# A change to a kernel

A Trainium2 kernel in Tile. Each change is traced through the code before it is run; then its result is given, and at the end why.

## The inputs

From the reference program:

~~~python
kernel_name = 'mk_conv_attn_hybrid_d4_conv_nhwc128_9c205d'
~~~

The reference program's inputs, by name, type and shape:

~~~text
x: float32 [8, 56, 56, 128]
L0_conv_w_in: float32 [128, 128]
L0_conv_b_in: float32 [128]
L0_conv_dw_w: float32 [128, 1, 3, 3]
L0_conv_dw_b: float32 [128]
L0_conv_bn_g: float32 [128]
L0_conv_bn_b: float32 [128]
L0_conv_bn_m: float32 [128]
L0_conv_bn_v: float32 [128]
L0_conv_w_off: float32 [128, 72]
L0_conv_b_off: float32 [72]
L0_conv_w_msk: float32 [128, 36]
L0_conv_b_msk: float32 [36]
L0_conv_w_out: float32 [128, 128]
L0_conv_b_out: float32 [128]
L0_conv_ln1_g: float32 [128]
L0_conv_ln1_b: float32 [128]
L0_conv_w_fc1: float32 [128, 512]
L0_conv_b_fc1: float32 [512]
L0_conv_w_fc2: float32 [512, 128]
L0_conv_b_fc2: float32 [128]
L0_conv_ln2_g: float32 [128]
L0_conv_ln2_b: float32 [128]
L0_conv_gamma1: float32 [128]
L0_conv_gamma2: float32 [128]
L2_attn_W_k: float32 [128, 128]
L2_attn_W_q: float32 [128, 128]
L2_attn_W_v: float32 [128, 128]
L2_attn_W_o: float32 [128, 128]
L2_ffn_gate_w: float32 [64, 128]
L2_ffn_gate_b: float32 [64]
L2_ffn_weight1: float32 [64, 129, 512]
L2_ffn_weight2: float32 [64, 513, 128]
L3_attn_w_in: float32 [384, 128]
L3_attn_w_out: float32 [128, 128]
L3_attn_b_out: float32 [128]
L3_attn_ln_w: float32 [128]
L3_ffn_gate_w: float32 [64, 128]
L3_ffn_gate_b: float32 [64]
L3_ffn_weight1: float32 [64, 129, 512]
L3_ffn_weight2: float32 [64, 513, 128]
~~~

## The kernel

This version passes the check below. Parts that the changes do not touch are left out, as marked.

~~~python
from contextlib import ExitStack
import concourse.bass as bass
import concourse.tile as tile
from concourse import mybir
from concourse._compat import with_exitstack
from concourse.masks import make_identity
F32 = mybir.dt.float32
I32 = mybir.dt.int32
AF = mybir.ActivationFunctionType
ALU = mybir.AluOpType
AX = mybir.AxisListType
PSUM = bass.MemoryType.PSUM
DRAM = bass.MemoryType.DRAM
NB, IH, IW, C = 8, 56, 56, 128
S = IH * IW
T = 112
NT = S // T
GT = 4
NG = NT // GT
QC = GT * T
# ... lines 21 to 36 left out
E, HID, EG = 64, 512, 4
# ... lines 38 to 40 left out
TG, NTT = 4, NB * S // 128
QB, NJ = 512, S // 512
REST = S - NJ * QB
# ... lines 44 to 92 left out
def transpose_group(nc, k, ps, tag, dst, src, copy):
    p = ps.tile([128, GT, T], F32, tag=tag, name="p_tr")
    for i in range(GT):
        nc.tensor.transpose(p[:, i, :], src[:, i, :], k.ident[:T, :T])
    copy(dst, p.rearrange("p a b -> p (a b)"))
def conv_layer(tc, k, x, w, z):
    nc = tc.nc
    n_batch = x.shape[0]
    with ExitStack() as ctx:
        cp = ctx.enter_context(tc.tile_pool(name="l0c", bufs=1))
        dp = ctx.enter_context(tc.tile_pool(name="l0d", bufs=1, space=DRAM))
# ... lines 104 to 115 left out
        q.w1 = cp.tile([C, R4], F32, name="w1")
        nc.sync.dma_start(q.w1, w["w_fc1"])
        q.w2 = cp.tile([C, 4, C], F32, name="w2")
        nc.sync.dma_start(q.w2, w["w_fc2"].rearrange("(f p) c -> p f c", p=128))
        q.b1 = col(nc, cp, w["b_fc1"], "b1")
        q.b_out = col(nc, cp, w["b_out"], "b_out")
        q.b2 = col(nc, cp, w["b_fc2"], "b2")
# ... lines 123 to 133 left out
        with ExitStack() as pre:
            ip = pre.enter_context(tc.tile_pool(name="l0i", bufs=1))
# ... lines 136 to 175 left out
            hp = pre.enter_context(tc.tile_pool(name="l0h", bufs=2))
# ... lines 177 to 345 left out
def sample_near(tc, k, q, n_batch):
    nc = tc.nc
    with ExitStack() as ctx:
        bp = ctx.enter_context(tc.tile_pool(name="snb", bufs=1))
        op = ctx.enter_context(tc.tile_pool(name="sno", bufs=1))
        xp = ctx.enter_context(tc.tile_pool(name="snx", bufs=3))
        hp = ctx.enter_context(tc.tile_pool(name="snh", bufs=1))
        rp = ctx.enter_context(tc.tile_pool(name="snr", bufs=2))
        wp = ctx.enter_context(tc.tile_pool(name="snw", bufs=2))
        ps = ctx.enter_context(tc.tile_pool(name="sns", bufs=4, space=PSUM))
        pst = ctx.enter_context(tc.tile_pool(name="snt", bufs=2, space=PSUM))
        psp = ctx.enter_context(tc.tile_pool(name="snp", bufs=2, space=PSUM))
        WS = KP * GRP + SW * GRP - (PX - 1) * GRP
# ... lines 359 to 365 left out
        def weights(n):
            nc.gpsimd.memset(windows[:, :, :, : 5 * GRP], 0.0)
            for r0 in range(0, PH, 2):
# ... lines 369 to 392 left out
                for p in range(NP):
                    i, j = p // 3, p % 3
                    pr = rp.tile([T, 2 * PX, 3, 3 * GRP], F32, name="pr")[:, : n_r * PX]
# ... lines 396 to 405 left out
        def turn(t):
            first = t * WS - (t // PX * SW + t % PX) * GRP
# ... lines 408 to 411 left out
            copy = nc.vector.tensor_copy if t % 3 == 2 else nc.scalar.copy
# ... lines 413 to 438 left out
        def finish(n, r, xt, zt):
            p = ps.tile([C, QC], F32, tag="m", name="p_y")
            nc.tensor.matmul(
                p,
                q.w_out,
                smp[:, r * GT : (r + 1) * GT].rearrange("p t a -> p (t a)"),
                start=True,
                stop=True,
            )
            yT = wp.tile([C, QC], F32, name="yT")
            nc.scalar.activation(yT, p, AF.Identity, bias=q.b_out)
            yield from mlp(tc, k, q, wp, ps, n, r, yT, xt, zt)
# ... lines 451 to 454 left out
        drain([weights(0)])
# ... lines 456 to 529 left out
    nc.scalar.activation(mT, p, AF.Identity, bias=q.b2)
# ... lines 531 to 538 left out
def sample_any(tc, k, q, x, n):
    nc = tc.nc
    with ExitStack() as ctx:
        bp = ctx.enter_context(tc.tile_pool(name="sab", bufs=1))
        wp = ctx.enter_context(tc.tile_pool(name="saw", bufs=1))
        ps = ctx.enter_context(tc.tile_pool(name="sap", bufs=6, space=PSUM))
        idx = bp.tile([T, NT, GP], I32, name="idx")
        wt = bp.tile([T, NT, GP, 4], F32, name="wt4")
        with tc.tile_pool(name="sac", bufs=1) as tp:
            corner_table(tc, k, q, x, n, tp, ps)
        with tc.tile_pool(name="saa", bufs=1) as tp:
# ... lines 550 to 590 left out
def corner_table(tc, k, q, x, n, bp, ps):
# ... lines 592 to 596 left out
    xp = bp.tile([C, XPAD], F32, name="xp")
# ... lines 598 to 616 left out
    for i in range(PT):
# ... lines 618 to 631 left out
        src = p.rearrange("p c (g d) -> p g c d", g=GRP)
# ... lines 633 to 653 left out
    py = bp.tile([T, 1], F32, name="py")
# ... lines 655 to 683 left out
    at = bp.tile([T, 2, NT, GP], F32, name="at")
# ... lines 685 to 724 left out
def whiten_layer(tc, k, z, y):
    nc = tc.nc
    n_half = -(-WCOLS // WSTEP) // 2
    first = (0, -WHALF % WSTEP)
# ... lines 729 to 731 left out
    with ExitStack() as ctx:
        bp = ctx.enter_context(tc.tile_pool(name="l1b", bufs=1))
        wp = ctx.enter_context(tc.tile_pool(name="l1w", bufs=3))
        sp = ctx.enter_context(tc.tile_pool(name="l1s", bufs=2))
        ps = ctx.enter_context(tc.tile_pool(name="l1p", bufs=3, space=PSUM))
# ... lines 737 to 749 left out
        for h in range(2):
            rows = slice(h * WB, (h + 1) * WB)
# ... lines 752 to 813 left out
        for _ in range(WITER):
# ... lines 815 to 834 left out
        for c in range(0, WHALF, WC):
# ... lines 836 to 848 left out
            for h in range(2):
                k_, off = divmod(h * WHALF + c, IW * C)
# ... lines 851 to 857 left out
def load_tokens(nc, dst, src):
    nc.sync.dma_start(dst, src.rearrange("(t p) c -> p t c", p=T))
# ... lines 860 to 875 left out
def attention_keys(tc, k, w, yv, kT_out, va_out, low, bias, small, sels):
    nc = tc.nc
    n_b = yv.shape[0]
    with ExitStack() as ctx:
        cp = ctx.enter_context(tc.tile_pool(name="akc", bufs=1))
        zero = cp.tile([128, S], F32, name="zero")
        nc.gpsimd.memset(zero, 0.0)
        for sel in sels:
            rows = sel.rearrange("(r s) o -> r (s o)", s=S)
            for a in range(0, n_b * E, 128):
                nc.scalar.dma_start(rows[a : a + 128], zero)
        bp = ctx.enter_context(tc.tile_pool(name="akb", bufs=2))
        ps = ctx.enter_context(tc.tile_pool(name="akp", bufs=6, space=PSUM))
        vas = []
        for i in range(2):
            va = cp.tile([128, 2, KT, 4, 32], F32, name=f"va{i}")
# ... lines 892 to 897 left out
        for n in range(n_b):
# ... lines 899 to 914 left out
            kT = bp.tile([128, 2, S], F32, name="kT", bufs=1)
# ... lines 916 to 931 left out
            va = vas[n % 2]
# ... lines 933 to 963 left out
        nc.vector.tensor_scalar(bias, low, 1.0, None, ALU.subtract)
# ... lines 965 to 969 left out
def first_rows(nc, pool):
    first = pool.tile([128, 2], F32, name="first")
    nc.gpsimd.memset(first[:E, :1], 0.0)
    nc.gpsimd.memset(first[E:, :1], float(S))
    nc.gpsimd.iota(
        first[:, 1:],
        pattern=[[0, 1]],
        base=0,
        channel_multiplier=S,
# ... lines 979 to 993 stand in the diff
    yield "any"
    idx = wp.tile([128, 8], mybir.dt.uint32, name="idx")
    nc.vector.max_index(idx, best, pr)
    ntop = wp.tile([128, 1], F32, name="ntop")
    nc.vector.tensor_scalar(ntop, best[:, :1], -1.0, None, ALU.mult)
    for _ in range(pause):
        yield "any"
    tots = wp.tile([128, parts], F32, name="tots")
    for i in range(parts):
        some = pr[:, i * n : (i + 1) * n]
        nc.scalar.activation(
            some, some, AF.Exp, bias=ntop, accum_out=tots[:, i : i + 1]
        )
        if pause:
            yield "any"
    vals = wp.tile([128, 8], F32, name="vals")
    nc.scalar.activation(vals, best, AF.Exp, bias=ntop)
    at = wp.tile([128, 2, 8], F32, name="at")
# ... lines 1012 to 1036 left out
        for _ in range(min(pause, 2)):
# ... lines 1038 to 1056 left out
    for _ in range(1 + pause):
# ... lines 1058 to 1060 left out
    for j in range(8):
# ... lines 1062 to 1069 left out
        if pause and j % 2:
            yield "any"
    nc.vector.tensor_reduce(pool, got.rearrange("p j c -> p c j"), AX.X, ALU.add)
    if pause:
        yield "any"
# ... lines 1075 to 1077 left out
    nc.vector.tensor_copy(x_out, p)
    if not pause:
        yield from spread_values()
# ... lines 1081 to 1098 stand in the diff
        psa = ctx.enter_context(tc.tile_pool(name="ata", bufs=1, space=PSUM))
# ... lines 1100 to 1105 stand in the diff
        for g in range(2):
            for j in range(4):
                a = 64 * g + DK * j
                nc.sync.dma_start(wo[32 * j : 32 * j + DK, g], w.wo[a : a + DK])
# ... lines 1110 to 1136 stand in the diff
                va.rearrange("p t j d -> p (t j d)"),
                va_in[n, g, :, c * QB : c * QB + tiles * 128],
            )
            keys[n, g, c] = kT, va
        def key_tile(n, g, t, j):
            kT = keys[n, g, t // 4][0]
            m = min(128, S - 128 * t)
            a = t % 4 * 128
            return kT[32 * j : 32 * j + 32, a : a + m]
# ... lines 1146 to 1148 left out
        def scores(b, i):
            kind, ts = b.steps[i]
            q = keys[b.n, b.g, b.j][0]
            width = q.shape[1]
            m = min(128, S - 128 * ts[0])
            ss = [pss.tile([128, 2, QB], F32, tag="s", name="p_s") for _ in range(2)]
            for u, t in enumerate(ts):
                for j in range(4):
# ... lines 1157 to 1159 left out
                        q[32 * j : 32 * j + 32],
                        start=True,
                        stop=True,
# ... lines 1163 to 1174 stand in the diff
                return
# ... lines 1176 to 1182 stand in the diff
                nc.vector.transpose(
                    x[:, :, a, 2 * h : 2 * h + 2].rearrange("p q h b f -> p (h b) q f"),
                    e.rearrange("p h (b q f) -> p (h b) q f", b=4, q=4),
# ... lines 1186 to 1192 stand in the diff
                if {u, v} == {2, 3}:
                    nc.gpsimd.tensor_copy(dst, src)
                else:
                    nc.sync.dma_start(dst, src)
            for u in range(4):
                r = slice(32 * u, 32 * u + 32)
                nc.gpsimd.tensor_copy(into[r, u], x[r, u])
        def weighted(b, i, av):
            kind, ts = b.steps[i]
            es = exps.pop((b, i))
            width = keys[b.n, b.g, b.j][0].shape[1]
            m = min(128, S - 128 * ts[0])
            for u, t in enumerate(ts):
                for j in range(4):
                    nc.tensor.matmul(
# ... lines 1208 to 1211 left out
                        stop=(i == len(b.steps) - 1 and u == len(ts) - 1),
                    )
        def transposed_sums(b, i):
            yt = turned.pop((b, i))
            p = psm.tile([128, QB], F32, tag="a", name="p_t")
            for c in range(4):
                if c == 2:
                    yield
                for j in range(4):
                    nc.tensor.matmul(
                        p[32 * j : 32 * j + 32, : QB // 2],
                        value_tile(b.n, b.g, 4 * b.j + c, j),
                        yt[:, :, :, j, c].rearrange("p q a f -> p a q f"),
                        start=(c == 0),
                        stop=(c == 3),
                    )
            add(b, i // 2, p[:, : QB // 2], [i % 2])
        def add(b, c, p, halves):
            if (b.n, b.g, c) not in accs:
                accs[b.n, b.g, c] = ap.tile([128, QB], F32, name="acc"), set()
            acc, begun = accs[b.n, b.g, c]
            some = begun & set(halves)
            assert some in (set(), set(halves))
            to = acc[:, halves[0] * (QB // 2) : (halves[-1] + 1) * (QB // 2)]
            if some:
                nc.vector.tensor_tensor(to, to, p, ALU.add)
            else:
                nc.vector.tensor_copy(to, p)
# ... lines 1240 to 1248 stand in the diff
                rows = slice(c * QB, c * QB + width)
# ... lines 1250 to 1256 stand in the diff
                nc.vector.transpose(x.rearrange("p b d -> p (b d)"), acc)
                r = wp.tile([128, QB // 32], F32, name="r")[:, : width // 32]
                nc.vector.reciprocal(r, x[:, :, DK])
# ... lines 1260 to 1266 left out
                yield "any"
                yield "any"
                yield "pe"
                p = psm.tile([128, 4, C], F32, tag="a", name="p_o")[:m, :nt]
                for i in range(nt):
                    nc.tensor.matmul(
                        p[:, i], acc[:, i * m : (i + 1) * m], wo[:, g], start=True, stop=True
                    )
                nc.vector.tensor_tensor(tg, tg, p, ALU.add)
# ... lines 1276 to 1282 stand in the diff
                st = wp.tile([128, 4, 6], F32, name="st")
                mv = wp.tile([128, 4, 2], F32, name="mv")
                for i in range(nt):
                    nc.vector.bn_stats(st[:m, i], tg[:, i])
# ... lines 1287 to 1291 left out
                yield "any"
                yield "any"
                yield "any"
# ... lines 1295 to 1297 left out
                yield "any"
                xn = wp.tile([128, 4, C], F32, tag="xn", name="xn")[:m, :nt]
                for i in range(nt):
                    nc.scalar.activation(
                        xn[:, i],
                        tg[:, i],
                        AF.Identity,
                        bias=ms[:, i : i + 1],
                        scale=rs[:, i : i + 1],
                    )
                yield "any"
                yield "pe"
                p = psm.tile([128, QB], F32, tag="a", name="p_xt")[:, :width]
# ... lines 1311 to 1314 left out
                xT = wp.tile([C, QB], F32, name="xT")[:, :width]
                nc.scalar.copy(xT, p)
                yield "any"
                yield "pe"
                e = slice(E * h, E * h + E)
# ... lines 1320 to 1333 stand in the diff
                return False
            used = wants[0] == "pe"
            try:
                wants[0] = next(later[0])
            except StopIteration:
                later.pop(0)
                wants[0] = "any"
            return used
        def ready(at):
            return pend and at - pend[0][0] >= LAG
        line = [(b, i) for b in steps for i in range(len(b.steps))]
        for c in (0, NJ, 1, 2):
            load(0, 0, c)
# ... lines 1347 to 1352 stand in the diff
            if in_part in (4, 8, 12):
                load(b.n, b.g, 3 + in_part // 4 - 1)
            if in_part in (64, 70, 76, 82) and (b.n, b.g) != parts[-1]:
                nxt = parts[parts.index((b.n, b.g)) + 1]
                load(*nxt, (0, NJ, 1, 2)[(in_part - 64) // 6])
# ... lines 1358 to 1360 left out
            want = later and wants[0] == "pe"
            if half:
                next(half.pop(), None)
                turn_taken = True
                go_on(False)
            elif ready(at) and not (turn_taken and want):
                half.append(transposed_sums(*pend.pop(0)[1]))
                next(half[0])
                go_on(False)
            else:
                turn_taken = False
                go_on(True)
            if i == 0:
                av = psa.tile([128, QB], F32, tag="av", name="av")
            weighted(b, i, av)
# ... lines 1376 to 1389 stand in the diff
            if ends and ends[0][0] <= at and not any(
# ... lines 1391 to 1431 stand in the diff
        nc.tensor.transpose(
            p[:, i].rearrange("p j d -> p (j d)"),
            av_sb[:, i * T : (i + 1) * T],
# ... lines 1435 to 1438 left out
    nc.vector.tensor_tensor(
        att[:, c * GT : (c + 1) * GT, 64 * g : 64 * g + 64].rearrange(
            "p i (j d) -> p i j d", j=4
        ),
        p[:, :, :, :DK],
        r.unsqueeze(3).to_broadcast([T, GT, 4, DK]),
        ALU.mult,
    )
def attention_any(tc, k, w, kT_in, va_in, att, g):
# ... lines 1448 to 1454 stand in the diff
        kT = bp.tile([128, S], F32, name="kT")
        nc.sync.dma_start(kT, kT_in)
        va = bp.tile([128, KT, 4, 32], F32, name="va")
        nc.sync.dma_start(va.rearrange("p t j d -> p (t j d)"), va_in)
        qT = bp.tile([128, S], F32, name="qT")
        nc.vector.tensor_scalar(qT, kT, w.one16, None, ALU.subtract)
        part = bp.tile([T, NT, 4, 4], F32, name="part")
        top = bp.tile([T, NT, 4, 32], F32, name="top")
        nc.gpsimd.memset(top, 0.0)
        n = S // 8
        for t in range(NT):
            for j in range(4):
                rows = slice(32 * j, 32 * j + DK)
                for c in range(4):
                    p = pss.tile([T, 2, 512], F32, tag="s", name="p_max")
                    for u in range(2):
                        a = (2 * c + u) * n
                        nc.tensor.matmul(
                            p[:, u, :n],
                            qT[rows, t * T : (t + 1) * T],
                            kT[rows, a : a + n],
# ... lines 1476 to 1498 left out
        for c in range(NG):
            av = psa.tile([128, QC], F32, tag="av", name="av")
            for t, m in key_tiles():
                for jj in range(2):
                    s = pss.tile([128, 2, 512], F32, tag="s", name="p_s")
                    for u in range(2):
                        rows = slice(32 * (2 * jj + u), 32 * (2 * jj + u) + 32)
# ... lines 1506 to 1528 left out
    nc.vector.tensor_reduce(top, pr, AX.X, ALU.max, negate=True)
    tot = wp.tile([E, 1], F32, name="tot")
    nc.scalar.activation(pr, pr, AF.Exp, bias=top, accum_out=tot)
# ... lines 1532 to 1537 left out
def route(tc, k, t_sb, gate_w, gate_b, pool_out, sel_out):
    nc = tc.nc
    with ExitStack() as ctx:
        bp = ctx.enter_context(tc.tile_pool(name="rtb", bufs=1))
        wp = ctx.enter_context(tc.tile_pool(name="rtw", bufs=2))
        ps = ctx.enter_context(tc.tile_pool(name="rtp", bufs=4, space=PSUM))
        ps1 = ctx.enter_context(tc.tile_pool(name="rtp1", bufs=1, space=PSUM))
        xn = bp.tile([T, NT, C], F32, name="xn")
        xT = bp.tile([C, S], F32, name="xT")
        norm_and_transpose(nc, k, wp, ps, "m", t_sb, xn, xT)
        pr = bp.tile([E, S], F32, name="pr")
        for c in range(NG):
            cols = slice(c * QC, (c + 1) * QC)
            p = ps.tile([E, QC], F32, tag="m", name="p_g")
            nc.tensor.matmul(p, gate_w, xT[:, cols], start=True, stop=True)
            nc.vector.tensor_scalar(pr[:, cols], p, gate_b, None, ALU.add)
        sel = bp.tile([E, S], F32, name="sel")
        select_tokens(nc, wp, pr, sel)
        nc.sync.dma_start(sel_out, sel)
        acc = ps1.tile([C, E], F32, name="acc")
        for g in range(NG):
            p = ps.tile([T, GT, E], F32, tag="m", name="p_sel")
            for i in range(GT):
                t = g * GT + i
                nc.tensor.transpose(
                    p[:, i], sel[:, t * T : (t + 1) * T], k.ident[:E, :E]
                )
            sT = wp.tile([T, GT, E], F32, name="sT")
            nc.scalar.copy(sT, p)
            for i in range(GT):
                t = g * GT + i
                nc.tensor.matmul(
                    acc, xn[:, t], sT[:, i], start=(t == 0), stop=(t == NT - 1)
                )
        out = wp.tile([C, E], F32, name="pooled")
        nc.vector.tensor_copy(out, acc)
        nc.sync.dma_start(pool_out, out)
def spread(tc, t_sb, sel_in, out_in):
    nc = tc.nc
    with ExitStack() as ctx:
        bp = ctx.enter_context(tc.tile_pool(name="spb", bufs=1))
        ps = ctx.enter_context(tc.tile_pool(name="spp", bufs=3, space=PSUM))
# ... lines 1580 to 1583 left out
        for g in range(NG):
# ... lines 1585 to 1590 left out
            tiles = slice(g * GT, (g + 1) * GT)
# ... lines 1592 to 1595 left out
        bp = ctx.enter_context(tc.tile_pool(name="lcb", bufs=1))
        wp = ctx.enter_context(tc.tile_pool(name="lcw", bufs=3))
        ps = ctx.enter_context(tc.tile_pool(name="lcp", bufs=4, space=PSUM))
# ... lines 1599 to 1633 left out
def context_weights(tc, k, w, pool, ctx_in, max_in):
    nc = tc.nc
    n_b = ctx_in.shape[0]
    cw = pool.tile([C, C], F32, name="cw")
    with ExitStack() as ctx:
        bp = ctx.enter_context(tc.tile_pool(name="cwb", bufs=1))
        ps = ctx.enter_context(tc.tile_pool(name="cwp", bufs=1, space=PSUM))
        parts = bp.tile([C, n_b, C + 1], F32, name="parts")
# ... lines 1642 to 1647 left out
        nc.scalar.activation(tops, tops, AF.Exp, bias=top)
# ... lines 1649 to 1671 left out
def linear_attention(tc, k, w, cw, t_sb, xT_in):
    nc = tc.nc
    G = GT * H3
    with ExitStack() as ctx:
        bp = ctx.enter_context(tc.tile_pool(name="lab", bufs=1))
        wp = ctx.enter_context(tc.tile_pool(name="law", bufs=3))
        ps = ctx.enter_context(tc.tile_pool(name="lap", bufs=6, space=PSUM))
# ... lines 1679 to 1681 left out
        for g in range(NG):
# ... lines 1683 to 1700 left out
            qT = wp.tile([C, QC], F32, name="qT")
# ... lines 1702 to 1720 left out
def pieces(lo, n):
    out = []
    while n:
        b, at = divmod(lo, S)
        m = min(n, S - at)
        out.append((b, at, m))
        lo, n = lo + m, n - m
    return out
def staggered(gens):
    flight = []
    for g in gens:
        flight.append(g)
        advance(flight, len(flight))
    while flight:
        advance(flight, len(flight))
# ... lines 1736 to 1761 stand in the diff
        for g in gs:
            self.fetch1(g)
            self.fetch2(g)
def expert_layer(tc, k, weights, x, out, between=None):
    nc = tc.nc
    n_b = out.shape[0]
    n_g = E // EG
    with ExitStack() as ctx:
        ctx.enter_context(tc.manual_schedule(engines=None))
        cp = ctx.enter_context(tc.tile_pool(name="elc", bufs=1))
        hp = ctx.enter_context(tc.tile_pool(name="elh", bufs=3))
        ps = ctx.enter_context(tc.tile_pool(name="elp", bufs=2, space=PSUM))
        o_all = cp.tile([128, n_g, C], F32, name="o_all")
        hs, hTs = {}, {}
        b1s, b2s = {}, {}
        def biases(g):
            es = slice(g * EG, g * EG + EG)
            b1s[g] = hp.tile([EG, HID], F32, name="b1")
            nc.scalar.dma_start(b1s[g], weights.weight1[es, C, :])
# ... lines 1781 to 1787 stand in the diff
                nc.tensor.matmul(p[r], x[:, g * EG + i], w1[:, i], start=True, stop=False)
            nc.tensor.matmul(p, k.rows4, b1, start=False, stop=True)
            hs[g] = hp.tile([128, HID], F32, name="h")
            nc.scalar.activation(hs[g], p, AF.Gelu)
        def turned(g):
            h = hs.pop(g)
            p = ps.tile([128, 4, 128], F32, tag="t", name="p_ht")
            for f in range(4):
                nc.tensor.transpose(p[:, f], h[:, f * 128 : (f + 1) * 128], k.ident)
# ... lines 1797 to 1803 stand in the diff
                for i in range(EG):
                    r = slice(32 * i, 32 * i + 32)
                    nc.tensor.matmul(
                        p[r], hT[:, f, r], w2[:, i, f], start=(f == 0), stop=False
                    )
            nc.tensor.matmul(p, k.rows4, b2, start=False, stop=True)
# ... lines 1810 to 1812 left out
        for i in range(n_g + 2):
            if i < n_g:
                hidden(i)
                if i + 2 < n_g:
                    weights.fetch1(i + 2)
# ... lines 1818 to 1837 left out
def spread_group(nc, pool, p, g, sel_in, oe):
    at = 0
# ... lines 1840 to 1843 left out
    for b, a, m in runs:
        rows = slice(E * (b % 2), E * (b % 2) + E)
# ... lines 1846 to 1848 left out
    for i in range(TG):
        b = (g * TG + i) * 128 // S
        rows = slice(E * (b % 2), E * (b % 2) + E) if len(runs) == 1 else slice(0, 2 * E)
# ... lines 1852 to 1870 left out
def bounded_sums(tc, k, w, t, sel_in, oe_in, qT_out, total):
    nc = tc.nc
    with ExitStack() as ctx:
        bp = ctx.enter_context(tc.tile_pool(name="bsb", bufs=1))
        sp = ctx.enter_context(tc.tile_pool(name="bss", bufs=3))
        wp = ctx.enter_context(tc.tile_pool(name="bsw", bufs=3))
        ps = ctx.enter_context(tc.tile_pool(name="bsp", bufs=3, space=PSUM))
# ... lines 1878 to 1886 left out
        def group(g):
            tg = t[:, g * TG : (g + 1) * TG]
# ... lines 1889 to 1947 left out
            qT = wp.tile([C, TG * 128], F32, name="qT", bufs=2)
# ... lines 1949 to 1955 left out
        bp = ctx.enter_context(tc.tile_pool(name="owb", bufs=1))
        ps = ctx.enter_context(tc.tile_pool(name="owp", bufs=1, space=PSUM))
# ... lines 1958 to 1987 left out
):
    nc = tc.nc
    gate_w, gate_b = gate
    HT = 2 * S // 128
    with ExitStack() as ctx:
        bp = ctx.enter_context(tc.tile_pool(name="orb", bufs=1))
        sp = ctx.enter_context(tc.tile_pool(name="ors", bufs=1))
        pp = ctx.enter_context(tc.tile_pool(name="orr", bufs=2))
        wp = ctx.enter_context(tc.tile_pool(name="orw", bufs=3))
        ps = ctx.enter_context(tc.tile_pool(name="orp", bufs=4, space=PSUM))
        ps2 = ctx.enter_context(tc.tile_pool(name="orq", bufs=2, space=PSUM))
        first = first_rows(nc, bp)
        prs = {}
# ... lines 2001 to 2003 left out
        def group(g):
            cols = slice(g * TG * 128, (g + 1) * TG * 128)
            qT = wp.tile([C, TG, 128], F32, name="qT", bufs=4)
# ... lines 2007 to 2019 left out
            tg = t[:, g * TG : (g + 1) * TG]
# ... lines 2021 to 2053 left out
            for b, a, m in pieces(g * TG * 128, TG * 128):
                if b // 2 not in prs:
                    prs[b // 2] = pp.tile([128, S], F32, name="pr")
# ... lines 2057 to 2060 left out
                nc.scalar.activation(
# ... lines 2062 to 2064 left out
                    bias=gate_b[r],
# ... lines 2066 to 2084 left out
def last_spread(tc, k, t, sel_in, oe_in, out):
    nc = tc.nc
    ov = flat_tiles(out)
    with ExitStack() as ctx:
        sp = ctx.enter_context(tc.tile_pool(name="lss", bufs=3))
        ps = ctx.enter_context(tc.tile_pool(name="lsp", bufs=6, space=PSUM))
        bp = ctx.enter_context(tc.tile_pool(name="lsb", bufs=1))
        oe = load_experts(nc, bp, oe_in)
        def group(g):
            tg = t[:, g * TG : (g + 1) * TG]
# ... lines 2095 to 2101 left out
    with tc.tile_pool(name="kbp", bufs=1, space=PSUM) as ps:
# ... lines 2103 to 2137 left out
def token_layers(tc, k, a, y, out):
    nc = tc.nc
    n_b = out.shape[0]
    with ExitStack() as ctx:
        cp = ctx.enter_context(tc.tile_pool(name="tlc", bufs=1))
        dp = ctx.enter_context(tc.tile_pool(name="tld", bufs=1, space=DRAM))
        t_a = dp.tile([n_b, S, C], F32, name="t_a")
        t_b = dp.tile([n_b, S, C], F32, name="t_b")
        t_c = dp.tile([n_b, S, C], F32, name="t_c")
        kT_d = dp.tile([n_b, 2, 128, S], F32, name="kT_d")
        va_d = dp.tile([n_b, 2, 128, KT * 128], F32, name="va_d")
# ... lines 2149 to 2151 left out
        sel_f = [dp.tile([n_b * E * S, 1], F32, name=f"sel_d{i}") for i in range(2)]
        sel_d = [
            a.rearrange("(n e s) o -> n e (s o)", n=n_b, e=E) for a in sel_f
        ]
        pool_d = [dp.tile([n_b, C, E], F32, name=f"pool_d{i}") for i in range(2)]
        oe_d = [dp.tile([n_b, E, C], F32, name=f"oe_d{i}") for i in range(2)]
        w = Consts()
        with (
            tc.tile_pool(name="tlp", bufs=2, space=PSUM) as ps,
            tc.tile_pool(name="tlr", bufs=1) as rp,
        ):
# ... lines 2163 to 2172 left out
            gates = [
                gate_weights(
                    nc, k, cp, rp, ps, a[f"L{i}_ffn_gate_w"], a[f"L{i}_ffn_gate_b"], f"gate{i}"
# ... lines 2176 to 2183 left out
        with tc.tile_pool(name="tlk", bufs=1) as rp:
# ... lines 2185 to 2187 left out
        yv = y.rearrange("n h w c -> n (h w) c")
        low = cp.tile([128, 1], F32, name="low")
        bias = cp.tile([128, 1], F32, name="bias")
        small = cp.tile([1, 1], I32, name="small")
        attention_keys(tc, k, w, yv, kT_d, va_d, low, bias, small, sel_f)
        qT_d = dp.tile([C, n_b * S], F32, name="qT_d")
# ... lines 2194 to 2229 stand in the diff
                total = up.tile([C, C + 1], F32, name="total")
                bounded_sums(tc, k, w, t, sel_d[0], oe_d[0], qT_d, total)
                cw2 = up.tile([C, 2 * C], F32, name="cw2")
                output_weights(tc, k, w, total, cw2)
                outputs_and_routes(
                    tc, k, w, cw2, gates[1], t, qT_d, t_p, sel_f[1], x, weights
                )
        with both.Else():
            for m in range(n_b // 2):
                nc.sync.dma_start(pairs[m], t_q[m])
            with tc.For_i(0, n_b) as n:
                with tc.tile_pool(name="tok2", bufs=1) as up:
                    tn = up.tile([T, NT, C], F32, name="t")
                    load_tokens(nc, tn, t_a[n])
                    spread(tc, tn, sel_d[0][n], oe_d[0][n])
                    nc.sync.dma_start(t_b[n].rearrange("(t p) c -> p t c", p=T), tn)
                    linear_context(tc, k, w, tn, xT_d[n], ctx_d[n], max_d[n])
            with tc.tile_pool(name="tok5", bufs=1) as up:
                cw = context_weights(tc, k, w, up, ctx_d, max_d)
                with tc.For_i(0, n_b) as n:
# ... lines 2250 to 2253 left out
                    gw, gb = gates[1]
# ... lines 2255 to 2262 left out
def conv_attn_hybrid_kernel(ctx, tc, a, out):
    cp = ctx.enter_context(tc.tile_pool(name="const", bufs=1))
    dp = ctx.enter_context(tc.tile_pool(name="between", bufs=1, space=DRAM))
    n_b = a["x"].shape[0]
# ... lines 2267 to 2287 left out
_OUT = ((NB, IH, IW, C), "float32")
def kernel(**inputs):
# ... lines 2290 to 2300 left out
    shape, dtype = _OUT
# ... lines 2302 to 2308 left out
~~~

## The check

Each version is built for the chip and then run in the instruction-level simulator with its race detector on. The run must end, and the outputs must be finite and agree with the reference within bounds. A version can fail by a data race, a semaphore race, a deadlock, NaN or inf, wrong values, a read of memory that it has not written, or a refusal by the build. The simulator fills memory that was never written with NaN and refuses most reads of bytes that still belong to an earlier tile. Tile gives a tile its slot at its first write; tiles of one tag take their slots in the order in which the code first writes them, while other ready work may be reordered; a deadlock over slots is found when the kernel is built.

## Change 1, to the kernel above

~~~diff
--- before.py
+++ after.py
@@ -979,15 +979,13 @@
         allow_small_or_imprecise_dtypes=True,
     )
     return first
-def choose(nc, k, wp, sp, ps, first, pr, m, rows, sel_out, x_out, pause=0):
+def choose(
+    nc, k, wp, sp, ps, first, pr, m, rows, sel_out, x_out, pause=0, bests=None
+):
     parts = 4 if pause else 1
     n = S // parts
     best = wp.tile([128, 8], F32, name="best")
-    if pause:
-        bests = wp.tile([128, parts, 8], F32, name="bests")
-        for i in range(parts):
-            nc.vector.max(bests[:, i], pr[:, i * n : (i + 1) * n])
-            yield "any"
+    if bests is not None:
         nc.vector.max(best, bests.rearrange("p a b -> p (a b)"))
     else:
         nc.vector.max(best, pr)
@@ -1081,18 +1079,18 @@
 class Block:
     def __init__(self, n, g, j, steps):
         self.n, self.g, self.j, self.steps = n, g, j, steps
-def attend(tc, k, w, bias, y, kT_in, va_in, t_out, gate, pool_out, sel_out):
+def attend(
+    tc, k, w, bias, y, kT_in, va_in, t_out, gate, xr, sel_out, room, room2, first_loads
+):
     nc = tc.nc
     n_b = y.shape[0]
     gate_w, gate_b = gate
     yf = y.rearrange("n h w c -> n (h w) c")
     with ExitStack() as ctx:
         ctx.enter_context(tc.manual_schedule(engines=None))
-        kp = ctx.enter_context(tc.tile_pool(name="atk", bufs=9))
+        kp = ctx.enter_context(tc.tile_pool(name="atk", bufs=2))
         bp = ctx.enter_context(tc.tile_pool(name="atb", bufs=1))
-        ep = ctx.enter_context(tc.tile_pool(name="ate", bufs=6))
-        xp = ctx.enter_context(tc.tile_pool(name="atx", bufs=2))
-        yp = ctx.enter_context(tc.tile_pool(name="aty", bufs=3))
+        vp = ctx.enter_context(tc.tile_pool(name="atv", bufs=1))
         ap = ctx.enter_context(tc.tile_pool(name="atc", bufs=13))
         wp = ctx.enter_context(tc.tile_pool(name="atw", bufs=1))
         pss = ctx.enter_context(tc.tile_pool(name="ats", bufs=3, space=PSUM))
@@ -1100,6 +1098,21 @@
         psm = ctx.enter_context(tc.tile_pool(name="atm", bufs=1, space=PSUM))
         dp = ctx.enter_context(tc.tile_pool(name="atd", bufs=1, space=DRAM))
         half_way = [dp.tile([S, C], F32, name=f"t_h{i}") for i in range(2)]
+        big = room.rearrange("p a b -> p (a b)")
+        def cut(ap, n):
+            return [ap[:, i : i + n] for i in range(0, ap.shape[1], n)]
+        squares = cut(big[:, : 5 * 8 * QB], 8 * QB)
+        kTs = cut(big[:, 5 * 8 * QB :], QB)
+        es_at = cut(room2[:, : 6 * 2 * QB], 2 * QB)
+        vas = cut(room2[:, 6 * 2 * QB :], QB)
+        more = vp.tile([128, (len(kTs) - len(vas)) * QB], F32, name="vas")
+        vas += cut(more, QB)
+        turns = {"x": (squares[:2], []), "y": (squares[2:], [])}
+        turns.update({"e": (es_at, []), "kT": (kTs, []), "va": (vas, [])})
+        def slot(name):
+            all_, used = turns[name]
+            used.append(None)
+            return all_[(len(used) - 1) % len(all_)]
         first = first_rows(nc, bp)
         wo = bp.tile([128, 2, C], F32, name="wo")
         nc.gpsimd.memset(wo, 0.0)
@@ -1110,27 +1123,30 @@
         parts = [(n, g) for n in range(n_b) for g in range(2)]
         steps = []
         for n, g in parts:
+            last = (n, g) == parts[-1]
             for j in range(NJ):
                 own = [("own", [t]) for t in (*range(4 * j, 4 * j + 4), KT - 1)]
                 others = [(j + d) % NJ for d in range(1, 4 if 2 * j < NJ else 3)]
+                if last:
+                    others = range(j + 1, NJ)
                 us = [2 * c + u for c in others for u in range(2)]
                 kinds = []
                 for i, u in enumerate(us):
                     kinds += [("off", [2 * u]), ("off", [2 * u + 1])]
-                    while len(own) * len(us) > 5 * (len(us) - 1 - i):
+                    while len(others) > 1 and len(own) * len(us) > 5 * (len(us) - 1 - i):
                         kinds.append(own.pop(0))
-                steps.append(Block(n, g, j, kinds))
-                if j == 2:
+                steps.append(Block(n, g, j, kinds + own))
+                if j == (0 if last else 2):
                     kinds = [("own", list(range(t, t + 8))) for t in range(0, KT - 1, 8)]
                     steps.append(Block(n, g, NJ, kinds + [("own", [KT - 1])]))
         keys, accs, exps, later, pend = {}, {}, {}, [], []
         def load(n, g, c):
             if c < NJ:
-                kT = kp.tile([128, QB], F32, name="kT")
-                va = kp.tile([128, 4, 4, 32], F32, name="va")
+                kT = slot("kT")
+                va = slot("va").rearrange("p (t j d) -> p t j d", t=4, j=4)
             else:
-                kT = kp.tile([128, REST], F32, name="kTr", bufs=2)
-                va = kp.tile([128, 1, 4, 32], F32, name="var", bufs=2)
+                kT = kp.tile([128, REST], F32, name="kTr")
+                va = kp.tile([128, 1, 4, 32], F32, name="var")
             m, tiles = kT.shape[1], va.shape[1]
             nc.sync.dma_start(kT, kT_in[n, g, :, c * QB : c * QB + m])
             nc.sync.dma_start(
@@ -1163,12 +1179,16 @@
                     )
             es = []
             for s in ss:
-                e = ep.tile([128, 2, QB], F32, name="e")
+                e = slot("e").rearrange("p (h f) -> p h f", h=2)
                 cols = slice(0, len(ts) * width)
                 nc.scalar.activation(e[:m, :, cols], s[:m, :, cols], AF.Exp, bias=bias[:m])
                 es.append(e)
             exps[b, i] = es
         turned = {}
+        def square(name):
+            return slot(name).rearrange(
+                "p (q a h b f) -> p q a h b f", q=4, a=2, h=4, b=4
+            )
         def turn(b, i):
             kind, (t, *_) = b.steps[i]
             if kind != "off":
@@ -1176,7 +1196,7 @@
             es = exps[b, i]
             a = t % 2
             if a == 0:
-                x = xp.tile([128, 4, 2, 4, 4, 32], F32, name="x")
+                x = square("x")
                 turned[b, t // 2] = x
             x = turned[b, t // 2]
             for h, e in enumerate(es):
@@ -1186,7 +1206,7 @@
                 )
             if a == 0:
                 return
-            into = yp.tile([128, 4, 2, 4, 4, 32], F32, name="y")
+            into = square("y")
             turned[b, t // 2] = into
             for u, v in MOVES:
                 dst, src = into[32 * v : 32 * v + 32, u], x[32 * u : 32 * u + 32, v]
@@ -1240,9 +1260,15 @@
             begun |= set(halves)
         def finish(n, g):
             h = n % 2
+            last = (n, g) == parts[-1]
+            queue = nc.scalar if last else nc.sync
             if g and h == 0:
                 prs[n // 2] = bp.tile([128, S], F32, name="pr")
-            for c in range(NJ + 1):
+            if g and h:
+                bests = bp.tile([128, NJ + 1, 8], F32, name="bests")
+            for c in (0, NJ, *range(1, NJ)) if last else range(NJ + 1):
+                while last and not summed(c):
+                    yield "any"
                 width = min(QB, S - c * QB)
                 m = min(128, width)
                 nt = width // m
@@ -1250,7 +1276,7 @@
                 t_sb = wp.tile([128, 4, C], F32, name="t", bufs=2)
                 tg = t_sb[:m, :nt]
                 src = half_way[h][rows] if g else yf[n, rows]
-                nc.sync.dma_start(tg, src.rearrange("(i p) c -> p i c", p=m))
+                queue.dma_start(tg, src.rearrange("(i p) c -> p i c", p=m))
                 acc = accs.pop((n, g, c))[0]
                 x = wp.tile([128, QB // 32, 32], F32, tag="xn", name="turned")
                 x = x[:, : width // 32]
@@ -1276,7 +1302,7 @@
                 yield "any"
                 at = slice(h * S + c * QB, h * S + c * QB + width)
                 dst = t_out[n // 2][at] if g else half_way[h][rows]
-                nc.sync.dma_start(dst.rearrange("(i p) c -> p i c", p=m), tg)
+                queue.dma_start(dst.rearrange("(i p) c -> p i c", p=m), tg)
                 if not g:
                     continue
                 pr = prs[n // 2]
@@ -1320,14 +1346,28 @@
                 p = psm.tile([128, QB], F32, tag="a", name="p_g")[e, :width]
                 nc.tensor.matmul(p, gate_w, xT, start=True, stop=True)
                 nc.vector.tensor_scalar(pr[e, rows], p, gate_b[e], None, ALU.add)
+                if h:
+                    nc.vector.max(bests[:, c], pr[:, rows])
             if g and h:
                 m = n // 2
-                out = wp.tile([C, 2, E], F32, name="pooled")
                 yield from choose(
-                    nc, k, wp, bp, psm, first, prs.pop(m), m, t_out[m], sel_out, out, 4
-                )
-                nc.sync.dma_start(pool_out[2 * m : 2 * m + 2].rearrange("n c e -> c n e"), out)
-        prs, ends = {}, []
+                    nc,
+                    k,
+                    wp,
+                    bp,
+                    psm,
+                    first,
+                    prs.pop(m),
+                    m,
+                    t_out[m],
+                    sel_out,
+                    xr[:, 2 * m : 2 * m + 2],
+                    0 if last else 4,
+                    bests,
+                )
+        prs, ends, ended = {}, [], set()
+        def summed(c):
+            return c in ended and not half and not any(x[1][1] // 2 == c for x in pend)
         wants = ["any"]
         def go_on(pe_free):
             if not later or (wants[0] == "pe" and not pe_free):
@@ -1347,6 +1387,7 @@
         scores(*line[0])
         turn(*line[0])
         av, in_part, turn_taken, half = None, 0, False, []
+        loads = list(first_loads)
         for at, (b, i) in enumerate(line):
             if b.j == 0 and i == 0:
                 in_part = 0
@@ -1376,14 +1417,19 @@
             kind, ts = b.steps[i]
             if kind == "off" and ts[0] % 2:
                 pend.append((at, (b, ts[0] // 2)))
+            last = (b.n, b.g) == parts[-1]
             if i == len(b.steps) - 1:
+                if last:
+                    ended.add(b.j)
                 if b.j < NJ:
                     add(b, b.j, av, [0, 1])
                 else:
                     acc = ap.tile([128, REST], F32, name="acc_r", bufs=3)
                     nc.vector.tensor_copy(acc, av[:, :REST])
                     accs[b.n, b.g, NJ] = acc, None
-                if b.j == NJ - 1:
+                if last and b.j == 0:
+                    later.append(finish(b.n, b.g))
+                if b.j == NJ - 1 and not last:
                     ends.append((at + 4, b.n, b.g))
             if at + 1 < len(line):
                 turn(*line[at + 1])
@@ -1391,41 +1437,44 @@
                 (x[1][0].n, x[1][0].g) == ends[0][1:] for x in pend
             ) and not half:
                 later.append(finish(*ends.pop(0)[1:]))
-        for _, x in pend:
-            half.append(transposed_sums(*x))
-        for x in half:
-            for _ in x:
-                pass
-        for _, n, g in ends:
-            later.append(finish(n, g))
+            if last and b.j in (NJ - 2, NJ - 1):
+                go_on(True)
+                squared = b.j == NJ - 1 or i > max(
+                    x for x, step in enumerate(b.steps) if step[0] == "off"
+                )
+                if squared and not pend and not half and len(loads) > 2:
+                    loads.pop(0)()
+        assert not pend and not half and not ends
         while later:
             go_on(True)
-def attend_any(tc, k, w, yv, kT_in, va_in, t_out, gate_w, gate_b, pool_out, sel_out):
+            if loads:
+                loads.pop(0)()
+        while loads:
+            loads.pop(0)()
+def attend_any(
+    tc, k, w, yv, kT_in, va_in, t_out, gate_w, gate_b, pool_out, sel_out, t, att
+):
     nc = tc.nc
     n_b = yv.shape[0]
     with tc.For_i(0, n_b) as n:
-        with tc.tile_pool(name="tok1", bufs=1) as tp:
-            t = tp.tile([T, NT, C], F32, name="t")
-            load_tokens(nc, t, yv[n])
-            with ExitStack() as ctx:
-                bp = ctx.enter_context(tc.tile_pool(name="aab", bufs=1))
-                wp = ctx.enter_context(tc.tile_pool(name="aaw", bufs=2))
-                att = bp.tile([T, NT, C], F32, name="att")
-                for g in range(2):
-                    attention_any(tc, k, w, kT_in[n, g], va_in[n, g], att, g)
-                psm = ctx.enter_context(tc.tile_pool(name="aam", bufs=2, space=PSUM))
-                for g in range(NG):
-                    tiles = slice(g * GT, (g + 1) * GT)
-                    aT = wp.tile([C, QC], F32, name="aT")
-                    transpose_group(nc, k, psm, "m", aT, att[:, tiles], nc.scalar.copy)
-                    p = psm.tile([T, GT, C], F32, tag="m", name="p_o")
-                    for i in range(GT):
-                        nc.tensor.matmul(
-                            p[:, i], aT[:, i * T : (i + 1) * T], w.wo, start=True, stop=True
-                        )
-                    nc.vector.tensor_tensor(t[:, tiles], t[:, tiles], p, ALU.add)
-            nc.sync.dma_start(t_out[n].rearrange("(t p) c -> p t c", p=T), t)
-            route(tc, k, t, gate_w, gate_b, pool_out[n], sel_out[n])
+        load_tokens(nc, t, yv[n])
+        with ExitStack() as ctx:
+            wp = ctx.enter_context(tc.tile_pool(name="aaw", bufs=2))
+            for g in range(2):
+                attention_any(tc, k, w, kT_in[n, g], va_in[n, g], att, g)
+            psm = ctx.enter_context(tc.tile_pool(name="aam", bufs=2, space=PSUM))
+            for g in range(NG):
+                tiles = slice(g * GT, (g + 1) * GT)
+                aT = wp.tile([C, QC], F32, name="aT")
+                transpose_group(nc, k, psm, "m", aT, att[:, tiles], nc.scalar.copy)
+                p = psm.tile([T, GT, C], F32, tag="m", name="p_o")
+                for i in range(GT):
+                    nc.tensor.matmul(
+                        p[:, i], aT[:, i * T : (i + 1) * T], w.wo, start=True, stop=True
+                    )
+                nc.vector.tensor_tensor(t[:, tiles], t[:, tiles], p, ALU.add)
+        nc.sync.dma_start(t_out[n].rearrange("(t p) c -> p t c", p=T), t)
+        route(tc, k, t, gate_w, gate_b, pool_out[n], sel_out[n])
 def divide(nc, k, wp, psm, av_sb, att, g, c):
     p = psm.tile([T, GT, 4, 32], F32, tag="m", name="p_av")
     for i in range(GT):
@@ -1448,7 +1497,7 @@
     nc = tc.nc
     with ExitStack() as ctx:
         bp = ctx.enter_context(tc.tile_pool(name="anb", bufs=1))
-        wp = ctx.enter_context(tc.tile_pool(name="anw", bufs=3))
+        wp = ctx.enter_context(tc.tile_pool(name="anw", bufs=2))
         pss = ctx.enter_context(tc.tile_pool(name="ans", bufs=2, space=PSUM))
         psa = ctx.enter_context(tc.tile_pool(name="ana", bufs=2, space=PSUM))
         psm = ctx.enter_context(tc.tile_pool(name="anm", bufs=2, space=PSUM))
@@ -1736,26 +1785,22 @@
 def flat_tiles(ap):
     return ap.rearrange("n s c -> (n s) c").rearrange("(i p) c -> p i c", p=128)
 class Weights:
-    def __init__(self, nc, pool, weight1, weight2):
-        self.nc, self.pool = nc, pool
+    def __init__(self, nc, room, weight1, weight2):
+        self.nc = nc
         self.weight1, self.weight2 = weight1, weight2
-        self.w1, self.w2 = {}, {}
-        for g in range(2):
-            self.w1[g] = pool.tile([C, EG, HID], F32, name="w1")
-            self.w2[g] = pool.tile([128, EG, 4, C], F32, name="w2")
+        n = EG * HID
+        r = [room[:, i * n : (i + 1) * n] for i in range(4)]
+        self.w1 = [x.rearrange("p (e h) -> p e h", e=EG) for x in r[:2]]
+        self.w2 = [x.rearrange("p (e f c) -> p e f c", e=EG, f=4) for x in r[2:]]
     def fetch1(self, g):
-        if g not in self.w1:
-            self.w1[g] = self.pool.tile([C, EG, HID], F32, name="w1")
         self.nc.sync.dma_start(
-            self.w1[g],
+            self.w1[g % 2],
             self.weight1[g * EG : g * EG + EG, :C, :].rearrange("e d h -> d e h"),
         )
     def fetch2(self, g):
-        if g not in self.w2:
-            self.w2[g] = self.pool.tile([128, EG, 4, C], F32, name="w2")
         for i in range(EG):
             self.nc.sync.dma_start(
-                self.w2[g][:, i],
+                self.w2[g % 2][:, i],
                 self.weight2[g * EG + i, :HID, :].rearrange("(f p) o -> p f o", p=128),
             )
     def begin(self, gs=range(2)):
@@ -1781,7 +1826,7 @@
             b2s[g] = hp.tile([EG, C], F32, name="b2", bufs=5)
             nc.scalar.dma_start(b2s[g], weights.weight2[es, HID, :])
         def hidden(g):
-            w1, b1 = weights.w1.pop(g), b1s.pop(g)
+            w1, b1 = weights.w1[g % 2], b1s.pop(g)
             p = ps.tile([128, HID], F32, tag="h", name="p_h")
             for i in range(EG):
                 r = slice(32 * i, 32 * i + 32)
@@ -1797,7 +1842,7 @@
             hTs[g] = hp.tile([128, 4, 128], F32, name="hT")
             nc.vector.tensor_copy(hTs[g], p)
         def result(g):
-            w2, b2 = weights.w2.pop(g), b2s.pop(g)
+            w2, b2 = weights.w2[g % 2], b2s.pop(g)
             hT = hTs.pop(g)
             p = ps.tile([128, C], F32, tag="o", name="p_o")
             for f in range(4):
@@ -2194,36 +2239,69 @@
         t_q = [dp.tile([2 * S, C], F32, name=f"t_q{i}") for i in range(n_b // 2)]
         t_p = [dp.tile([2 * S, C], F32, name=f"t_p{i}") for i in range(n_b // 2)]
         pairs = t_a.rearrange("(m h) s c -> m (h s) c", h=2)
+        tp = ctx.enter_context(tc.tile_pool(name="tlt", bufs=1))
+        t = tp.tile([128, NTT, C], F32, name="t_all")
+        xr = tp.tile([C, n_b, E], F32, name="xr")
+        room2 = tp.tile([128, 4 * EG * HID], F32, name="room2")
+        weights = Weights(nc, room2, a["L2_ffn_weight1"], a["L2_ffn_weight2"])
+        def tokens(m, h):
+            at, n = 49 * m + 25 * h, 25 - h
+            nc.sync.dma_start(
+                t[:, at : at + n],
+                t_q[m].rearrange("(i p) c -> p i c", p=128)[:, 25 * h : 25 * h + n],
+            )
+        first_loads = [
+            lambda m=m, h=h: tokens(m, h) for m in range(n_b // 2 - 1) for h in range(2)
+        ] + [lambda g=g: weights.begin([g]) for g in range(2)]
         taken = nc.values_load(small[0:1, 0:1], min_val=0, max_val=1)
         with tc.If(taken > 0) as both:
-            attend(tc, k, w, bias, y, kT_d, va_d, t_q, gates[0], pool_d[0], sel_f[0])
+            attend(
+                tc,
+                k,
+                w,
+                bias,
+                y,
+                kT_d,
+                va_d,
+                t_q,
+                gates[0],
+                xr,
+                sel_f[0],
+                t,
+                room2,
+                first_loads,
+            )
         with both.Else():
             gw, gb = gates[0]
-            attend_any(tc, k, w, yv, kT_d, va_d, t_a, gw, gb[:E], pool_d[0], sel_d[0])
+            attend_any(
+                tc,
+                k,
+                w,
+                yv,
+                kT_d,
+                va_d,
+                t_a,
+                gw,
+                gb[:E],
+                pool_d[0],
+                sel_d[0],
+                t[:T, :NT],
+                t[:T, NT : 2 * NT],
+            )
             for m in range(n_b // 2):
                 nc.sync.dma_start(t_q[m], pairs[m])
-        tp = ctx.enter_context(tc.tile_pool(name="tlt", bufs=1))
-        t = tp.tile([128, NTT, C], F32, name="t_all")
-        x = tp.tile([C, E, 32], F32, name="x")
+            nc.sync.dma_start(xr, pool_d[0].rearrange("n c e -> c n e"))
+            for f in first_loads:
+                f()
+        qp = ctx.enter_context(tc.tile_pool(name="tlx", bufs=1))
+        x = qp.tile([C, E, 32], F32, name="x")
         nc.gpsimd.memset(x, 0.0)
-        xr = tp.tile([C, n_b, E], F32, name="xr")
-        nc.sync.dma_start(xr, pool_d[0].rearrange("n c e -> c n e"))
         nc.vector.tensor_copy(x[:, :, :n_b], xr.rearrange("c n e -> c e n"))
-        def some_tokens(g):
-            m, h = divmod(g, 2)
-            if m < n_b // 2:
-                at, n = 49 * m + 25 * h, 25 - h
-                nc.sync.dma_start(
-                    t[:, at : at + n],
-                    t_q[m]
-                    .rearrange("(i p) c -> p i c", p=128)[:, 25 * h : 25 * h + n],
-                )
-        with tc.tile_pool(name="tle", bufs=2) as ep:
-            weights = Weights(nc, ep, a["L2_ffn_weight1"], a["L2_ffn_weight2"])
-            weights.begin()
-            expert_layer(tc, k, weights, x, oe_d[0], some_tokens)
-        fp = ctx.enter_context(tc.tile_pool(name="tlf", bufs=2))
-        weights = Weights(nc, fp, a["L3_ffn_weight1"], a["L3_ffn_weight2"])
+        def last_tokens(i):
+            if i < 2:
+                tokens(n_b // 2 - 1, i)
+        expert_layer(tc, k, weights, x, oe_d[0], last_tokens)
+        weights = Weights(nc, room2, a["L3_ffn_weight1"], a["L3_ffn_weight2"])
         bounded = nc.values_load(fits[0:1, 0:1], min_val=0, max_val=1)
         with tc.If(bounded > 0) as both:
             with tc.tile_pool(name="tlu", bufs=1) as up:
~~~

### Trace

1. Hunks in order.
- `choose`: takes `bests`; the partial maxima leave it.
- `attend` head: pools `ate`, `atx`, `aty` go, `atk` drops to 2, `atv` is new; `squares`, `kTs` are cut from `room` (`t_all`), `es_at`, `vas` from `room2` and `more`; `slot` rotates them.
- Step list: the last part gets `others = range(j + 1, NJ)` and its rest block after j = 0.
- `load`, `scores`, `turn`: tiles become slots.
- `finish`: new order for the last part, spin on `summed`, scalar DMA queue, `bests`, output into `xr`.
- Main loop: `ended`, early `finish`, `loads`, a closing `assert`.
- `attend_any`: `t`, `att` passed in; `anw` 3 to 2.
- `Weights`, `hidden`, `result`: views of `room`, index `g % 2`.
- `token_layers`: `t`, `xr`, `room2` allocated before the `If`; `first_loads`; pool `tlx`.

2. Slot counts. NTT = 8·3136/128 = 196, so `big` has 25088 columns. `squares` take 20480 (5 of 4096 = 4·2·4·4·32); 4608 remain, 9 `kTs`. `room2` has 8192: 6 `es_at` of 1024, 4 `vas` of 512, `more` adds 5. The counts 2, 3, 6, 9, 9 equal the old `bufs`.

3. Can a slot be rewritten before its last traced reader? With views, Tile orders accesses as traced, so a late reader would get new data silently.
- `e`: two per step; `scores` runs one step ahead (`scores(*line[0])` primes it; the loop call is left out), so four of six are live. `turn(at+1)` and `weighted` read within that span.
- `x`: read fully inside the `a == 1` call of `turn`, two slots alternate.
- `y`: read by `transposed_sums` after LAG steps. LAG is left out. Under `manual_schedule` the old three-slot tag made a fourth `y` write wait for release of the first. In the last part, blocks with `len(others) == 1` issue four off steps in a row: two squares, then five own steps; three slots cover it unless older squares are still pending.

4. `kT`/`va` rotation. Six slot loads per part over nine slots: part p uses 6p..6p+5. Next-part loads at `in_part` 64, 76, 82 take 6p+6..6p+8, the slots of chunks 3, 4, 5 of part p−1, finished. Loads at 4, 8, 12 take the slots of chunks 0, 1, 2 of part p−1. Its block 5 read chunks 0 and 1 in off steps; the pending sums use `value_tile(b.n, b.g, 4 * b.j + c, j)`, chunk 5, which is overwritten only at `in_part` 64. No live slot is hit.

5. Last-part step list. `5 * len(us) > 5 * (len(us) - 1 - i)` at i = 0 pops one own step, and at the final i all are popped. j = 0: 20 off + 5 own; then rest block (4 steps); j = 1: 21; j = 2: 17; j = 3: 13; j = 4: 4 off then 5 own; j = 5: `us` empty, 5 own. Pairs covered: 5+4+3+2+1 = 15 = all pairs of six, matching 3·3+3·2 = 15 before. In block 0, chunk 3 is first used at step about 10 (8 off plus 2 or 3 own), loaded at 4; chunk 4 at about 15, loaded at 8; chunk 5 at about 20, loaded at 12. Loads precede readers.

6. `summed(c)`. `pend` entries are `(at, (b, ts[0] // 2))`, so `x[1][1] // 2` is the target chunk, as in `add(b, i // 2, ...)`. Chunk c receives sums only from blocks j < c, all appended before c enters `ended`. Entries of the previous part only delay. `not half` covers a sum that is half traced. The rest chunk NJ enters `ended` with its `accs` entry in the same iteration, before the next `go_on`. `add` asserts equal halves: block c's final `add(.., [0, 1])` needs both or neither half begun; block 0 is first, and later chunks have both from block 0.

7. Closing `assert not pend and not half and not ends`. The last off step is block 4, i = 3; ten steps follow. Each square takes two iterations. Whether they drain depends on LAG, which is left out. `ends` for the previous part pops early in block 0, before `last and b.j == 0` appends the last `finish` at step 24, so order in `later` holds. `accs` has 13 slots: six old plus six new.

8. Token loads into `t` during `attend`. `loads` has 8 entries; `len(loads) > 2` releases the six token loads. Does one overwrite live data? They start only when `squared and not pend and not half`: no further `turn` writes a square, and all squares have been read. They reach tile 147, column 18816, below 20480, so `kTs` are untouched. They read `t_q[0..2]`, stored by earlier `finish` generators, which precede the last in `later`; the one for n = 5 ended parts earlier. `tokens(3, i)` covers the `kTs` region and runs in `expert_layer`, after the `If`.

9. Weight loads into `room2` come in `while later`, after every `weighted`. `finish` reads `accs`, not `es_at` or `vas`. `w1[0..1]`, `w2[0..1]` fill all 8192 columns. `fetch1(i + 2)` is traced after `hidden(i)`, which holds the last read of `w1[i % 2]`. The `fetch2` line is left out.

10. `bests` [128, 7, 8]: written for every c in 0..6 when `g and h`, before `choose`. `nc.vector.max(bests[:, c], pr[:, rows])` reads 128 partitions: rows 0..63 came from the `finish` of n−1, rows 64..127 from the line above. One SBUF input, width 512 or 64. With `pause` 0, `parts` = 1 and `tots` is [128, 1], the path `outputs_and_routes` may use; that call is left out. `xr[:, 2m:2m+2]` has the shape [C, 2, E] of `pooled`, and m = 0..3 fill it.

11. Else branch: `t[:T, :28]` and `t[:T, 28:56]` are disjoint; `first_loads` follow the stores to `t_q`. `xr` is loaded from `pool_d[0]`. The scalar queue is a legal HWDGE issuer for plain copies.

12. Space in `attend`, bytes per partition. Removed: `e` 24576, `x` 32768, `y` 49152, `kT` and `va` 36864 = 143360. Added: `t` 100352, `room2` 32768, `xr` 2048, `more` 10240, `bests` 224 = 145632, less `pooled` 512 and the old `bests` 128. Growth is under 2 KiB; the total cannot be formed. In `attend_any`, `t` and `att` (28672) leave and 135168 arrive; `route` adds `xn` 14336, `xT`, `pr`, `sel` 37632, about 187 KiB with work tiles, and `attention_any` has `kT`, `qT` 25088, `va` 12800, `top` 14336, `part` 1792, about 185 KiB before its work tiles. Constants are left out; the limit is about 208 KiB. Later phases keep 32768 for weights as before.

13. Weighing. No printed line shows a certain fault. Possible ones: lack of space in the Else branch, the closing `assert` depending on LAG, and a `y` slot reused early. The riskiest new access is the token load over `squares`, closed by `if squared and not pend and not half and len(loads) > 2`. The forecast is a pass.

Verdict before the run: it passes the check (chance of passing: 62 in 100).

### Result

The version deadlocked.

~~~text
DeadlockException: Deadlock detected!
Tile p_g_63981 (needed by I-63982, InstMatmult from kernel.py::1347) is waiting for a slot of tag 'a' of pool 'atm' (bufs=1); all of that tag's slots are held by p_t_63967.
If the tiles on a line above must be live at the same time, raise bufs= for their tag or give some of them another tag.
  line 2383, in kernel: with tile.TileContext(nc) as tc:
~~~

## Trying a fix

The message says that `p_g`, needed by a matmul, waits for tag `a` of pool `atm`, whose one slot `p_t` holds. `transposed_sums` writes `p_t` at `c == 0`, yields at `c == 2`, and `add` reads it only when resumed. Meanwhile the generator sits in `half`. The old calls respect this: after starting a half the loop calls `go_on(False)`, so a step that wants "pe" stays back. The change adds `go_on(True)` in blocks NJ - 2 and NJ - 1 at the end of the same iteration, with no look at `half`. `finish` then traces `p_g` between the two halves; the matmuls and `add` that would free `p_t` stand behind it in the manual order. The call must refuse "pe" steps while `half` is filled. More `atm` slots would need PSUM and leave the order wrong.

~~~diff
--- before.py
+++ after.py
@@ -1439,5 +1439,5 @@
                 later.append(finish(*ends.pop(0)[1:]))
             if last and b.j in (NJ - 2, NJ - 1):
-                go_on(True)
+                go_on(not half)
                 squared = b.j == NJ - 1 or i > max(
                     x for x, step in enumerate(b.steps) if step[0] == "off"
~~~

With `half` filled, `go_on(not half)` runs only "any" steps, so no `p_o`, `p_xt` or `p_g` is written while `p_t` is open. The closing loop starts after the assert that `half` is empty. "pe" steps move to later iterations and may hold a sum back by an iteration; about ten iterations after the last off step should absorb that, though LAG is left out. Space in the Else branch and the order of reused `y` slots remain untested, so a pass is likely, not sure. Chance of passing: 70 in 100.

The patched version passed the check.

The run confirms the cause and that the Else branch fits as built; the patched version was not run on a chip. The patch cures the fault: a "pe" step now waits until the half-traced sum is complete. It gives up only the freedom to trace such a step between the two halves. The closing assert holds in the patched order too. No other printed call needs mending. One clause of the try is too strong: a second slot of tag `a` would not leave the order wrong, since `p_g` and `p_t` would then have a slot each and the wait in the message would not arise. Space rules it out: the three `p_s` tiles of [128, 2, QB] take six of the eight PSUM banks, and `av` and tag `a` take one each.

## Why change 1 failed

The rule that decides is that a one-slot tag cannot hold two live tiles, and under `tc.manual_schedule(engines=None)` the write of the second must not stand, on its engine, ahead of instructions that the release of the first depends on. It comes from `bufs=1`, the shared `tag="a"` and the deadlock itself. Before the change, in the printed lines, `go_on(True)` stood in the loop only in the `else` branch, where `half` is empty, and after it once all halves were drained.

On a chip. The build stops while the instructions are being ordered, so no program exists and nothing reaches a chip.

The trace in hindsight. No step visited pool `atm` or the new `go_on(True)`. Step 1 listed the hunk without that call. Step 8 examined the guard just below it without asking why the call itself had none.

Step 6 said "`not half` covers a sum that is half traced". That protects only the start of a chunk in `finish`; the later `yield "pe"` points of a chunk already begun do not test `summed`. Step 13's "No printed line shows a certain fault" rested on this gap, though the shared one-slot tag, the `yield` at `c == 2` and the existing `go_on(False)` calls were printed.

Step 5's "at i = 0 pops one own step" is false for j = 3 and j = 4. For j = 3, `us` has four entries, and both 20 > 15 and 16 > 15 hold, so two are popped. For j = 4, `len(others) > 1` fails and none is popped, as the step's own list has it. The step total of 13 stands.

Step 4's "chunk 5, which is overwritten only at `in_part` 64" is false too. By the step's own count the loads at 64, 76 and 82 take the slots of chunks 3, 4 and 5, so chunk 5 is overwritten at 82. That is later still, and the step's conclusion stands.

The space that step 13 named first was no fault: the patched version leaves the Else branch unchanged and builds. The `y` rotation also stands unchanged in it, and its outputs agreed.

To carry over. When a change adds a call that advances one generator while another can be suspended mid-tile, list the tags both allocate from and their `bufs`. Check that each shared tag has a slot for every tile that can be live at once, or that the new call is guarded so that the open tile is released first, here by `half` being empty before a "pe" step.
